# A change to a kernel

A Trainium2 kernel in Tile for eight cores. Each change is traced through the code before it is run; then its result is given, and at the end why.

## The inputs

From the reference program:

~~~python
kernel_name = 'mk_adaln_d1_jaxref_r4_824275'
~~~

The reference program's inputs, by name, type and shape, before any split over the cores:

~~~text
L0_attn_x: bfloat16 [8, 512, 256]
L0_attn_W_attn: bfloat16 [256, 768]
L0_attn_b_attn: bfloat16 [768]
L0_attn_W_proj: bfloat16 [256, 256]
L0_attn_b_proj: bfloat16 [256]
L0_attn_bias_table: bfloat16 [32, 16]
L0_ffn_Wg: bfloat16 [8, 256]
L0_ffn_W1: bfloat16 [8, 512, 256]
L0_ffn_b1: bfloat16 [8, 512]
L0_ffn_A1: bfloat16 [8, 16, 256]
L0_ffn_B1: bfloat16 [8, 512, 16]
L0_ffn_W2: bfloat16 [8, 256, 512]
L0_ffn_b2: bfloat16 [8, 256]
L0_ffn_A2: bfloat16 [8, 16, 512]
L0_ffn_B2: bfloat16 [8, 256, 16]
L0_ffn_W3: bfloat16 [8, 512, 256]
L0_ffn_b3: bfloat16 [8, 512]
L0_ffn_A3: bfloat16 [8, 16, 256]
L0_ffn_B3: bfloat16 [8, 512, 16]
L0_c: bfloat16 [8, 256]
L0_wmod: bfloat16 [256, 1536]
~~~

## The kernel

This version passes the check below. Lines that stand in the diff are not repeated here, as marked.

~~~python
import math
import numpy as np
import concourse.bass as bass
from concourse import mybir
from concourse.kernels.custom_comms.operand import DstId, remote_transfer
from concourse.libnrt import PhysicalAddress, get_dma_mask_from_physical, logical_to_physical_core_id
_AX = ("core_a", "core_b", "hbm")
F32 = mybir.dt.float32
FR = mybir.dt.float32r
BF = mybir.dt.bfloat16
U32 = mybir.dt.uint32
AF = mybir.ActivationFunctionType
ALU = mybir.AluOpType
T = 512
NE = 8
GROUPS = [list(range(8))]
def input_shard_spec():
    s = {"L0_attn_x": (_AX, None, None), "L0_c": (_AX, None)}
    for n in ("W1", "A1", "B1", "W2", "A2", "B2", "W3", "A3", "B3"):
        s["L0_ffn_" + n] = (_AX, None, None)
    return s
def _bucket_diff():
    d = np.arange(384) - 127
    rp = np.maximum(d, 0)
    big = 16 + (np.log(np.maximum(rp, 1).astype(np.float32) / 16) / math.log(8) * 16).astype(np.int32)
    b = np.where(rp < 16, rp, np.minimum(big, 31))
    m = np.zeros((32, 384), np.float32)
    m[b, np.arange(384)] = 1.0
    m[31] -= 1.0
    return m
def kernel(tc, ins, outs):
    nc = tc.nc
    V, S, G, PE, SP = nc.vector, nc.scalar, nc.gpsimd, nc.tensor, nc.sync
# ... lines 34 to 54 stand in the diff
            return PS.tile([128, 512], F32, name="y", tag="y")
        def ps_m():
            return PS.tile([128, 512], F32, name="m", tag="m")
        def ct(shape, dt, name):
            return C.tile(shape, dt, name=name)
        att_pool = tc.sbuf_pool(name="att", bufs=1)
# ... lines 61 to 108 stand in the diff
        b2 = ct([8, 256], BF, "b2")
# ... lines 110 to 131 stand in the diff
            rs = ct([128, 4], F32, name + "rs")
            for tb in range(4):
                V.bn_stats(out=st[:, tb, :], in_=src[:, tb, :])
                V.bn_aggr(out=mv[:, tb, :], in_=st[:, tb, :])
            V.tensor_scalar(rs[:], mv[:, :, 1], 1e-5, None, ALU.add)
# ... lines 137 to 147 stand in the diff
        V.reciprocal(sg[:], sg[:])
        sl = ct([128, 2], F32, "sl")
        V.tensor_tensor(sl[:], sg[:], c_sb[:], ALU.mult)
# ... lines 151 to 192 stand in the diff
        S.activation(bex[:], bps[0:16, 0:384], AF.Exp)
        V.memset(bex[:, 0:127], 0.0)
        SP.dma_start(out=vec_d[:, :], in_=bex[:])
        E = at([128, 16, 256], F32, "E")
        base = vec_d[:, :]
# ... lines 198 to 242 stand in the diff
        lbT = at([16, 1280], BF, "lbT")
        V.tensor_copy(lbT[:], btp[:, 0:1280])
        mine = at([128, 3072], BF, "mine")
        for wi, (w, off) in enumerate(((w1, 0), (w3, 1))):
            for k in range(2):
                p = ps_m()
                for hb in range(4):
                    PE.matmul(p[:, 128 * hb:128 * hb + 128], w[:, hb, 128 * k:128 * k + 128], idb[:],
                              start=(hb == 0), stop=False, skip_group_check=True)
                PE.matmul(p[:], la[:, 256 * wi + 128 * k:256 * wi + 128 * k + 128], lbT[:, 512 * wi:512 * wi + 512],
                          start=False, stop=True, skip_group_check=True)
                o = mine[:, off * 1024 + 512 * k: off * 1024 + 512 * k + 512]
                (V.tensor_copy if k else S.copy)(o, p[:])
        for hh in range(2):
            p = ps_m()
            for h2 in range(2):
                hb = 2 * hh + h2
                for db in range(2):
                    PE.matmul(p[:, 256 * h2 + 128 * db:256 * h2 + 128 * db + 128], w2[:, db, 128 * hb:128 * hb + 128],
                              idb[:], start=(h2 == 0 and db == 0), stop=False, skip_group_check=True)
                PE.matmul(p[:, 256 * h2:256 * h2 + 256], la[:, 512 + 128 * hb:512 + 128 * hb + 128],
                          lbT[:, 1024:1280], start=False, stop=(h2 == 1), skip_group_check=True)
            (V.tensor_copy if hh else S.copy)(mine[:, 2048 + 512 * hh:2048 + 512 * hh + 512], p[:])
        every = ct([128, 8, 3072], BF, "every")
        with tc.collective(replica_groups=GROUPS, shared_outs=[every[:]], sems=1) as cc:
# ... lines 268 to 273 stand in the diff
        V.tensor_copy(b13c[:], b13p[:, 0:64])
        wgp = PS.tile([128, 1024], BF, name="mb", tag="m")
        for k in range(2):
# ... lines 277 to 375 stand in the diff
        def mt(shape, dt, name):
            return M.tile(shape, dt, name=name)
        mv2, rs2 = layernorm_stats(x1, "l2")
        xn2 = mt([128, 4, 256], F32, "xn2")
        for tb in range(4):
            V.tensor_scalar(xn2[:, tb, :], x1[:, tb, :], mv2[:, tb, 0:1], rs2[:, tb:tb + 1], ALU.subtract, ALU.mult)
# ... lines 382 to 388 stand in the diff
            V.tensor_scalar(h2f[:, k, :], h2p[:, k, :], cb(k), sb_(k), ALU.mult, ALU.add)
            S.activation(h2b[:, k, :], h2p[:, k, :], AF.Identity, scale=cb(k), bias=sb_(k))
        lgp = ps_m()
        for tb in range(4):
            for k in range(2):
                PE.matmul(lgp[:, 8 * tb:8 * tb + 8], h2f[:, k, 128 * tb:128 * tb + 128], wgT[:, k, :],
                          start=(k == 0), stop=(k == 1))
        lg = mt([128, 4, 8], F32, "lg")
        V.tensor_copy(lg[:], lgp[:, 0:32].rearrange("p (a e) -> p a e", a=4))
        m8 = mt([128, 4, 8], F32, "m8")
        i8 = ct([128, 4, 8], U32, "i8")
        for tb in range(4):
            V.max(m8[:, tb, :], lg[:, tb, :])
            V.max_index(i8[:, tb, :], m8[:, tb, :], lg[:, tb, :])
        wgt = ct([128, 4, 2], F32, "wgt")
        V.tensor_tensor(wgt[:, :, 1], m8[:, :, 1], m8[:, :, 0], ALU.subtract)
        S.activation(wgt[:, :, 1], wgt[:, :, 1], AF.Exp)
        V.tensor_scalar(wgt[:, :, 0], wgt[:, :, 1], 1.0, None, ALU.add)
        V.reciprocal(wgt[:, :, 0], wgt[:, :, 0])
        V.tensor_tensor(wgt[:, :, 1], wgt[:, :, 1], wgt[:, :, 0], ALU.mult)
        idx = ct([128, 4, 2], F32, "idx")
        V.tensor_copy(idx[:], i8[:, :, 0:2])
# ... lines 411 to 422 stand in the diff
        for a in range(2):
            p = ps_y()
            for t2 in range(2):
                PE.matmul(p[:, 256 * t2:256 * t2 + 256], gT[:, 128 * (2 * a + t2):128 * (2 * a + t2) + 128], b2[:],
                          start=True, stop=True)
            V.tensor_copy(acc[:, 2 * a:2 * a + 2, :].rearrange("p a d -> p (a d)"), p[:])
        oall = M.tile([128, 8, 1024], BF, name="oall")
        G.memset(oall[:], 0.0)
        for e in range(NE):
            gT_e = M.tile([128, 4, T], BF, name="ge", tag="ge", bufs=2)
            for hb in range(4):
                hp = ps_s()
                for w in range(2):
                    for k in range(2):
                        o = 1024 * w + 512 * k + 128 * hb
                        PE.matmul(hp[:, w, :], every[:, e, o:o + 128], h2b[:, k, :], start=(k == 0), stop=(k == 1))
                a1 = M.tile([128, T], BF, name="a1", tag="a1", bufs=3)
                S.activation(a1[:], hp[:, 0, :], AF.Silu, bias=b13c[:, 4 * e + hb:4 * e + hb + 1])
                V.scalar_tensor_tensor(gT_e[:, hb, :], hp[:, 1, :], b13c[:, 32 + 4 * e + hb:33 + 4 * e + hb], a1[:],
                                       ALU.add, ALU.mult)
            for a in range(2):
                p = (ps_y if a else ps_m)()
                for t2 in range(2):
                    tb = 2 * a + t2
                    for hb in range(4):
                        PE.matmul(p[:, 256 * t2:256 * t2 + 256], gT_e[:, hb, 128 * tb:128 * tb + 128],
                                  every[:, e, 2048 + 256 * hb:2048 + 256 * hb + 256], start=(hb == 0), stop=(hb == 3))
                for t2 in range(2):
                    tb = 2 * a + t2
                    V.scalar_tensor_tensor(acc[:, tb, :], p[:, 256 * t2:256 * t2 + 256], gate[:, tb, e:e + 1],
                                           acc[:, tb, :], ALU.mult, ALU.add)
        o_sb = mt([128, 4, 256], BF, "o_sb")
        ob = o_sb[:].rearrange("p a d -> p (a d)")
        V.tensor_tensor(acc[:], acc[:], gb.unsqueeze(1).broadcast_to((128, 4, 256)), ALU.mult)
        V.tensor_tensor(o_sb[:], acc[:], x1[:], ALU.add)
        NCH = 2
        CW = 1024 // NCH
        with tc.collective(replica_groups=GROUPS, shared_outs=[oall[:]], sems=NCH) as cc:
            for arm in tc.SwitchCoreId([mybir.EngineType.Pool], n=128):
                first = arm.logical - arm.logical % 8
                rank = arm.logical % 8
                src_p = int(arm) % 128
                dst_p = logical_to_physical_core_id(first, arm.node_id_4, trn_type="TRN2")
                pa = PhysicalAddress.from_phys(dst_p)
                mask = get_dma_mask_from_physical(src_p, dst_p)
                for ch in range(NCH):
                    cc.remote_dma_fused([remote_transfer(
                        dst_ids=[DstId(rid=pa.rid, pnc=pa.pnc)], dma_engine_mask=mask, remote_sem=cc.sems[ch].sem,
                        src=ob[:, CW * ch:CW * ch + CW], dst=oall[:, rank, CW * ch:CW * ch + CW])])
                if rank == 0:
                    for ch in range(NCH):
                        tot = sum(bin(get_dma_mask_from_physical(
                            logical_to_physical_core_id(first + r, arm.node_id_4, trn_type="TRN2"), dst_p)).count("1")
                            for r in range(8))
                        cc.wait_inc(cc.sems[ch], tot, acquire=[oall[:, :, CW * ch:CW * ch + CW]])
        for ch in range(NCH):
            for r in range(8):
                (SP if r % 2 else S).dma_start(
# ... lines 481 to 483 stand in the diff
~~~

## The check

Each version is built for the chip and then run in the instruction-level simulator with its race detector on. The run must end, and the outputs must be finite and agree with the reference within bounds. A version can fail by a data race, a semaphore race, a deadlock, NaN or inf, wrong values, a read of memory that it has not written, or a refusal by the build. The simulator fills memory that was never written with NaN and refuses most reads of bytes that still belong to an earlier tile. Tile gives a tile its slot at its first write; tiles of one tag take their slots in the order in which the code first writes them, while other ready work may be reordered; a deadlock over slots is found when the kernel is built.

## Change 1, to the kernel above

~~~diff
--- before.py
+++ after.py
@@ -34,21 +34,21 @@
     I = {k.replace("L0_", ""): v for k, v in ins.items()}
     import ml_dtypes
     oh_d = nc.inline_tensor(_bucket_diff().astype(ml_dtypes.bfloat16), name="c_bucket")
-    idt_np = np.eye(128, dtype=np.float32)
-    id_d = nc.inline_tensor(idt_np, name="c_ident")
-    idb_d = nc.inline_tensor(idt_np.astype(ml_dtypes.bfloat16), name="c_identb")
-    msk_np = np.zeros((128, 8), np.float32)
+    cst_np = np.zeros((128, 144), np.float32)
+    cst_np[:, 0:128] = np.eye(128)
     for p in range(128):
-        msk_np[p, (p // 16) % 2] = 0.25
-        msk_np[p, 4 + p // 32] = 1.0 if p % 32 == 16 else 0.0
-    msk_d = nc.inline_tensor(msk_np, name="c_mask")
-    io_d = nc.inline_tensor(np.tile(np.arange(8, dtype=np.float32), (128, 1)), name="c_iota")
+        cst_np[p, 128 + (p // 16) % 2] = 0.25
+        cst_np[p, 132 + p // 32] = 1.0 if p % 32 == 16 else 0.0
+    cst_np[:, 136:144] = np.arange(8)
+    cst_d = nc.inline_tensor(cst_np, name="c_const")
     vec_d = nc.dram_tensor("vecbias", [16, 384], F32)
+    ET = mybir.EngineType
     with (
         tc.sbuf_pool(name="cst", bufs=1) as C,
         tc.sbuf_pool(name="wrk", bufs=2) as W,
-        tc.psum_pool(name="ps", bufs=2) as PS,
     ):
+        ps_pool = tc.psum_pool(name="ps", bufs=2)
+        PS = ps_pool.__enter__()
         def ps_s():
             return PS.tile([128, 2, 512], F32, name="s", tag="s")
         def ps_y():
@@ -61,48 +61,58 @@
         A = att_pool.__enter__()
         def at(shape, dt, name):
             return A.tile(shape, dt, name=name)
+        S.preload_act_table_set("natural_log_exp_and_others")
+        c_sb = ct([128, 2], BF, "c_sb")
+        S.dma_start(out=c_sb[:], in_=I["c"][0].rearrange("(k p) -> p k", p=128))
         x_sb = ct([128, 4, 256], BF, "x_sb")
         SP.dma_start(out=x_sb[:], in_=I["attn_x"][0].rearrange("(tb p) d -> p tb d", p=128))
-        c_sb = ct([128, 2], BF, "c_sb")
-        S.dma_start(out=c_sb[:], in_=I["c"][0].rearrange("(k p) -> p k", p=128), )
-        idf = ct([128, 128], F32, "idf")
-        SP.dma_start(out=idf[:], in_=id_d[:, :])
-        idb = ct([128, 128], BF, "idb")
-        S.dma_start(out=idb[:], in_=idb_d[:, :])
-        wm = at([128, 2, 1536], BF, "wm")
-        SP.dma_start(out=wm[:], in_=I["wmod"][:, :].rearrange("(k p) o -> p k o", p=128))
         wa = at([128, 2, 768], BF, "wa")
         S.dma_start(out=wa[:], in_=I["attn_W_attn"][:, :].rearrange("(k p) o -> p k o", p=128))
-        msk = ct([128, 8], F32, "msk")
-        SP.dma_start(out=msk[:], in_=msk_d[:, :])
-        ba6 = ct([6, 128], BF, "ba6")
-        S.dma_start(out=ba6[:], in_=I["attn_b_attn"][:].rearrange("(o p) -> o p", p=128))
         tbl = ct([32, 16], BF, "tbl")
         SP.dma_start(out=tbl[:], in_=I["attn_bias_table"][:, :])
         oh = at([32, 384], BF, "oh")
         SP.dma_start(out=oh[:], in_=oh_d[:, :])
-        rows = ct([1, 512], BF, "rows")
-        SP.dma_start(out=rows[0:1, 0:256], in_=I["attn_b_attn"][512:768].unsqueeze(0))
-        SP.dma_start(out=rows[0:1, 256:512], in_=I["attn_b_proj"][:].unsqueeze(0))
+        wmv = I["wmod"][:, :].rearrange("(k p) o -> p k o", p=128)
+        wm = at([128, 2, 1536], BF, "wm")
+        SP.dma_start(out=wm[:, :, 0:512], in_=wmv[:, :, 0:512])
+        cst = ct([128, 144], F32, "cst")
+        SP.dma_start(out=cst[:], in_=cst_d[:, :])
+        idf, msk, io8 = cst[:, 0:128], cst[:, 128:136], cst[:, 136:144]
+        ba6 = ct([6, 128], BF, "ba6")
+        SP.dma_start(out=ba6[:], in_=I["attn_b_attn"][:].rearrange("(o p) -> o p", p=128))
+        rows = ct([1, 256], BF, "rows")
+        SP.dma_start(out=rows[:], in_=I["attn_b_attn"][512:768].unsqueeze(0))
+        w1 = A.tile([128, 4, 256], BF, name="w1", tag="w1")
+        SP.dma_start(out=w1[:], in_=I["ffn_W1"][0].rearrange("(hb p) d -> p hb d", p=128))
+        w3 = A.tile([128, 4, 256], BF, name="w3", tag="w3")
+        SP.dma_start(out=w3[:], in_=I["ffn_W3"][0].rearrange("(hb p) d -> p hb d", p=128))
+        w2 = at([128, 2, 512], BF, "w2")
+        SP.dma_start(out=w2[:], in_=I["ffn_W2"][0].rearrange("(db p) h -> p db h", p=128))
+        la = at([16, 1024], BF, "la")
+        SP.dma_start(out=la[:, 0:256], in_=I["ffn_A1"][0])
+        SP.dma_start(out=la[:, 256:512], in_=I["ffn_A3"][0])
+        SP.dma_start(out=la[:, 512:1024], in_=I["ffn_A2"][0])
+        lb = at([128, 10, 16], BF, "lb")
+        SP.dma_start(out=lb[:, 0:4, :], in_=I["ffn_B1"][0].rearrange("(hb p) r -> p hb r", p=128))
+        SP.dma_start(out=lb[:, 4:8, :], in_=I["ffn_B3"][0].rearrange("(hb p) r -> p hb r", p=128))
+        SP.dma_start(out=lb[:, 8:10, :], in_=I["ffn_B2"][0].rearrange("(db p) r -> p db r", p=128))
+        SP.dma_start(out=wm[:, :, 512:1536], in_=wmv[:, :, 512:1536])
+        vp = at([128, 4, 16, 128], FR, "vp")
+        vp6 = vp[:].rearrange("q i (b j p) c -> q i b j p c", b=2, j=4, p=2)
+        G.memset(vp[:].bitcast(F32), 0.0)
+        for j in range(4):
+            for b in range(2):
+                G.memset(vp6[:, :, b, j, :, 32 * j + 16:32 * j + 17].bitcast(F32), 1.0)
+        ones_r = ct([1, 128], FR, "ones_r")
+        G.memset(ones_r[:].bitcast(F32), 1.0)
         wp = at([128, 4, 256], BF, "wp")
         G.memset(wp[:], 0.0)
+        wpv = I["attn_W_proj"][:, :].rearrange("(b j p d) o -> j b d p o", b=2, j=4, p=2)
         for j in range(4):
-            SP.dma_start(out=wp[32 * j:32 * j + 16, :, :],
-                         in_=I["attn_W_proj"][:, :].rearrange("(g j d) o -> j d g o", j=4, d=16)[j])
-        w1 = at([128, 4, 256], BF, "w1")
-        S.dma_start(out=w1[:], in_=I["ffn_W1"][0].rearrange("(hb p) d -> p hb d", p=128))
-        w3 = at([128, 4, 256], BF, "w3")
-        S.dma_start(out=w3[:], in_=I["ffn_W3"][0].rearrange("(hb p) d -> p hb d", p=128))
-        w2 = at([128, 2, 512], BF, "w2")
-        S.dma_start(out=w2[:], in_=I["ffn_W2"][0].rearrange("(db p) h -> p db h", p=128))
-        la = at([16, 1024], BF, "la")
-        S.dma_start(out=la[:, 0:256], in_=I["ffn_A1"][0])
-        S.dma_start(out=la[:, 256:512], in_=I["ffn_A3"][0])
-        S.dma_start(out=la[:, 512:1024], in_=I["ffn_A2"][0])
-        lb = at([128, 10, 16], BF, "lb")
-        S.dma_start(out=lb[:, 0:4, :], in_=I["ffn_B1"][0].rearrange("(hb p) r -> p hb r", p=128))
-        S.dma_start(out=lb[:, 4:8, :], in_=I["ffn_B3"][0].rearrange("(hb p) r -> p hb r", p=128))
-        S.dma_start(out=lb[:, 8:10, :], in_=I["ffn_B2"][0].rearrange("(db p) r -> p db r", p=128))
+            for b in range(2):
+                SP.dma_start(out=wp[32 * j:32 * j + 16, 2 * b:2 * b + 2, :], in_=wpv[j, b])
+        bpb = at([128, 256], BF, "bpb")
+        SP.dma_start(out=bpb[:], in_=I["attn_b_proj"][:].unsqueeze(0).broadcast_to((128, 256)))
         b13 = at([64, 128], BF, "b13")
         SP.dma_start(out=b13[0:32, :], in_=I["ffn_b1"][:, :].rearrange("e (hb p) -> (e hb) p", p=128))
         SP.dma_start(out=b13[32:64, :], in_=I["ffn_b3"][:, :].rearrange("e (hb p) -> (e hb) p", p=128))
@@ -110,22 +120,6 @@
         SP.dma_start(out=b2[:], in_=I["ffn_b2"][:, :])
         wg = ct([8, 256], BF, "wg")
         SP.dma_start(out=wg[:], in_=I["ffn_Wg"][:, :])
-        io8 = ct([128, 8], F32, "io8")
-        SP.dma_start(out=io8[:], in_=io_d[:, :])
-        idr = ct([128, 128], FR, "idr")
-        V.tensor_copy(idr[:], idf[:])
-        selL = ct([128, 4], FR, "selL")
-        V.tensor_copy(selL[:], msk[:, 4:8])
-        vp = at([128, 4, 16, 128], FR, "vp")
-        G.memset(vp[:].bitcast(F32), 0.0)
-        for j in range(4):
-            G.memset(vp[:, :, j::4, 32 * j + 16:32 * j + 17].bitcast(F32), 1.0)
-        ones_r = ct([1, 128], FR, "ones_r")
-        G.memset(ones_r[:].bitcast(F32), 1.0)
-        wa_r = at([128, 2, 768], FR, "wa_r")
-        G.tensor_copy(wa_r[:], wa[:])
-        bv_r = ct([1, 256], FR, "bv_r")
-        V.tensor_copy(bv_r[:], rows[0:1, 0:256])
         def layernorm_stats(src, name):
             st = ct([128, 4, 6], F32, name + "st")
             mv = ct([128, 4, 2], F32, name + "mv")
@@ -137,11 +131,6 @@
             S.activation(rs[:], rs[:], AF.Ln)
             S.activation(rs[:], rs[:], AF.Exp, scale=-0.5)
             return mv, rs
-        mv1, rs1 = layernorm_stats(x_sb, "l1")
-        xn = A.tile([128, 4, 256], FR, name="xn", tag="xn")
-        for tb in range(4):
-            V.tensor_scalar(xn[:, tb, :], x_sb[:, tb, :], mv1[:, tb, 0:1], rs1[:, tb:tb + 1],
-                            ALU.subtract, ALU.mult)
         sg = ct([128, 2], F32, "sg")
         S.activation(sg[:], c_sb[:], AF.Exp, scale=-1.0)
         V.tensor_scalar(sg[:], sg[:], 1.0, None, ALU.add)
@@ -151,42 +140,6 @@
         shl = ct([128, 2, 2], BF, "shl")
         V.tensor_copy(shl[:, :, 0], sl[:])
         V.tensor_tensor(shl[:, :, 1], sl[:], shl[:, :, 0], ALU.subtract)
-        shb = at([128, 2, 2, 128], BF, "shb")
-        V.tensor_copy(shb[:], shl[:].unsqueeze(3).broadcast_to((128, 2, 2, 128)))
-        mps = ps_m()
-        cols = [0, 1, 3, 4]
-        for a, blk in enumerate(cols):
-            for m in range(2):
-                o = 2 * (2 * a + m)
-                for k in range(2):
-                    PE.matmul(mps[:, o:o + 2], wm[:, k, blk * 256 + m * 128: blk * 256 + m * 128 + 128],
-                              shl[:, k, :], start=(k == 0), stop=(k == 1))
-        mcol = ct([128, 8], F32, "mcol")
-        mcs = ct([128, 16], F32, "mcs")
-        V.tensor_copy(mcs[:], mps[:, 0:16])
-        mc2 = mcs[:].rearrange("p (a t) -> p a t", t=2)
-        V.tensor_tensor(mcol[:], mc2[:, :, 0], mc2[:, :, 1], ALU.add)
-        V.tensor_scalar(mcol[:, 2:4], mcol[:, 2:4], 1.0, None, ALU.add)
-        V.tensor_scalar(mcol[:, 6:8], mcol[:, 6:8], 1.0, None, ALU.add)
-        sa = lambda k: mcol[:, k:k + 1]
-        ca = lambda k: mcol[:, 2 + k:3 + k]
-        sb_ = lambda k: mcol[:, 4 + k:5 + k]
-        cb = lambda k: mcol[:, 6 + k:7 + k]
-        gps = ps_m()
-        for a, blk in enumerate((2, 5)):
-            n = 0
-            for k in range(2):
-                for hl in range(2):
-                    PE.matmul(gps[:, a * 256:a * 256 + 256], shb[:, k, hl, :],
-                              wm[:, k, blk * 256:blk * 256 + 256], start=(n == 0), stop=(n == 3))
-                    n += 1
-        gab = ct([128, 512], F32, "gab")
-        gsg = ct([128, 512], F32, "gsg")
-        V.tensor_scalar(gab[:], gps[:], -0.25, None, ALU.min)
-        V.scalar_tensor_tensor(gsg[:], gps[:], 0.25, gab[:], ALU.max, ALU.subtract)
-        V.scalar_tensor_tensor(gsg[:], gps[:], 0.0, gsg[:], ALU.is_ge, ALU.mult)
-        V.tensor_tensor(gab[:], gab[:], gsg[:], ALU.add)
-        ga, gb = gab[:, 0:256], gab[:, 256:512]
         bps = ps_m()
         PE.matmul(bps[0:16, 0:384], tbl[:], oh[:], start=True, stop=True)
         bex = ct([16, 384], F32, "bex")
@@ -198,45 +151,78 @@
         for q in range(4):
             src = bass.AP(tensor=base.tensor, offset=384 * 4 * q, ap=[[1, 128], [384, 4], [1, 256]])
             SP.dma_start(out=E[:, 4 * q:4 * q + 4, :], in_=src)
+        mv1, rs1 = layernorm_stats(x_sb, "l1")
+        idr = ct([128, 128], FR, "idr")
+        V.tensor_copy(idr[:], idf)
+        idb = ct([128, 128], BF, "idb")
+        V.tensor_copy(idb[:], idf)
+        xn = A.tile([128, 4, 256], FR, name="xn", tag="xn")
+        for tb in range(4):
+            V.tensor_scalar(xn[:, tb, :], x_sb[:, tb, :], mv1[:, tb, 0:1], rs1[:, tb:tb + 1],
+                            ALU.subtract, ALU.mult)
+        wa_r = at([128, 2, 768], FR, "wa_r")
+        S.copy(wa_r[:], wa[:])
+        mps = ps_m()
+        mcs = ct([128, 16], F32, "mcs")
+        mcol = ct([128, 8], F32, "mcol")
+        def mod_cols(a0, blks):
+            for a, blk in enumerate(blks):
+                for m in range(2):
+                    o = 2 * (2 * (a0 + a) + m)
+                    for k in range(2):
+                        PE.matmul(mps[:, o:o + 2], wm[:, k, blk * 256 + m * 128: blk * 256 + m * 128 + 128],
+                                  shl[:, k, :], start=(k == 0), stop=(k == 1))
+            V.tensor_copy(mcs[:, 4 * a0:4 * a0 + 8], mps[:, 4 * a0:4 * a0 + 8])
+            mc2 = mcs[:].rearrange("p (a t) -> p a t", t=2)[:, 2 * a0:2 * a0 + 4, :]
+            V.tensor_tensor(mcol[:, 2 * a0:2 * a0 + 4], mc2[:, :, 0], mc2[:, :, 1], ALU.add)
+            V.tensor_scalar(mcol[:, 2 * a0 + 2:2 * a0 + 4], mcol[:, 2 * a0 + 2:2 * a0 + 4], 1.0, None, ALU.add)
+        mod_cols(0, (0, 1))
+        sa = lambda k: mcol[:, k:k + 1]
+        ca = lambda k: mcol[:, 2 + k:3 + k]
+        sb_ = lambda k: mcol[:, 4 + k:5 + k]
+        cb = lambda k: mcol[:, 6 + k:7 + k]
         hps = ps_s()
         for tb in range(4):
             for k in range(2):
                 PE.matmul(hps[:, k, 128 * tb:128 * tb + 128], xn[:, tb, 128 * k:128 * k + 128], idr[:],
                           start=True, stop=True)
         hT = A.tile([128, 2, T], FR, name="hT", tag="hT")
-        V.tensor_scalar(hT[:, 0, :], hps[:, 0, :], ca(0), sa(0), ALU.mult, ALU.add)
-        S.activation(hT[:, 1, :], hps[:, 1, :], AF.Identity, scale=ca(1), bias=sa(1))
         hTr = at([128, 2, T], FR, "hTr")
+        rev = lambda ap: ap.rearrange("p (i c) -> p i c", i=4)[:, :, ::-1]
         for k in range(2):
-            G.tensor_copy(hTr[:, k, :].rearrange("p (i c) -> p i c", i=4),
-                          hT[:, k, :].bitcast(F32).rearrange("p (i c) -> p i c", i=4)[:, :, ::-1])
+            V.tensor_scalar(hT[:, k, :], hps[:, k, :], ca(k), sa(k), ALU.mult, ALU.add)
+            S.activation(hTr[:, k, :].rearrange("p (i c) -> p i c", i=4), rev(hps[:, k, :]), AF.Identity,
+                         scale=ca(k), bias=sa(k))
         bqp = PS.tile([128, 1024], BF, name="mb", tag="m")
         PE.transpose(bqp[:, 0:6], ba6[:], idb[0:6, 0:6])
         bqk = ct([128, 6], F32, "bqk")
         V.tensor_copy(bqk[:], bqp[:, 0:6])
-        qm = [[None, None], [None, None]]
-        kT = [None, None]
-        for b in range(2):
+        bv_r = ct([1, 256], FR, "bv_r")
+        V.tensor_copy(bv_r[:], rows[:])
+        qm = [[at([128, T], FR, f"qm{p}{b}") for b in range(2)] for p in range(2)]
+        kT = [at([128, T], FR, f"kT{b}") for b in range(2)]
+        def qk_proj(b):
             pq = ps_y()
             for k in range(2):
                 PE.matmul(pq[:], wa_r[:, k, 256 + 128 * b:256 + 128 * b + 128], hTr[:, k, :], start=(k == 0), stop=(k == 1))
-            kT[b] = at([128, T], FR, f"kT{b}")
             S.activation(kT[b][:], pq[:], AF.Identity, bias=bqk[:, 2 + b:3 + b])
             pq = ps_y()
             for k in range(2):
                 PE.matmul(pq[:], wa_r[:, k, 128 * b:128 * b + 128], hT[:, k, :], start=(k == 0), stop=(k == 1))
             for p in range(2):
-                qm[p][b] = at([128, T], FR, f"qm{p}{b}")
                 V.tensor_scalar(qm[p][b][:], pq[:], bqk[:, b:b + 1], msk[:, p:p + 1], ALU.add, ALU.mult)
+        qk_proj(0)
         pv = ps_s()
         for tb in range(4):
             o = pv[:, tb // 2, (tb % 2) * 256:(tb % 2) * 256 + 256]
             for k in range(2):
                 PE.matmul(o, hTr[:, k, 128 * tb:128 * tb + 128], wa_r[:, k, 512:768], start=(k == 0), stop=False)
             PE.matmul(o, ones_r[:], bv_r[:], start=False, stop=True)
-        pv5 = pv[:].rearrange("p a (c g j d) -> p (a c) g j d", c=2, j=4, d=16)
-        for j in range(4):
-            (V.tensor_copy if j % 2 else S.copy)(vp[:, :, j::4, 32 * j:32 * j + 16], pv5[:, :, :, j, :])
+        pv6 = pv[:].rearrange("q a (c b j p d) -> q (a c) b j p d", c=2, b=2, j=4, p=2, d=16)
+        for b in range(2):
+            for j in range(4):
+                (V.tensor_copy if j % 2 else S.copy)(vp6[:, :, b, j, :, 32 * j:32 * j + 16], pv6[:, :, b, j, :, :])
+        qk_proj(1)
         btp = PS.tile([16, 2048], BF, name="sb", tag="s")
         for i in range(10):
             PE.transpose(btp[:, 128 * i:128 * i + 128], lb[:, i, :], idb[:])
@@ -268,6 +254,19 @@
             (recv,) = cc.sems
             inc = cc.remote_dma_broadcast_einops(every[:], mine[:], remote_sem=recv, repeat="R p f -> S p R f")
             cc.wait_inc(recv, inc, acquire=[every[:]])
+        mod_cols(2, (3, 4))
+        shb = at([128, 2, 2, 128], BF, "shb")
+        G.tensor_copy(shb[:], shl[:].unsqueeze(3).broadcast_to((128, 2, 2, 128)))
+        gps = ps_m()
+        for a, blk in enumerate((2, 5)):
+            n = 0
+            for k in range(2):
+                for hl in range(2):
+                    PE.matmul(gps[:, a * 256:a * 256 + 256], shb[:, k, hl, :],
+                              wm[:, k, blk * 256:blk * 256 + 256], start=(n == 0), stop=(n == 3))
+                    n += 1
+        gab = ct([128, 512], F32, "gab")
+        S.copy(gab[:], gps[:])
         b13p = PS.tile([128, 1024], BF, name="mb", tag="m")
         PE.transpose(b13p[:, 0:64], b13[:], idb[0:64, 0:64])
         b13c = ct([128, 64], F32, "b13c")
@@ -277,99 +276,139 @@
             PE.transpose(wgp[:, 8 * k:8 * k + 8], wg[:, 128 * k:128 * k + 128], idb[0:8, 0:8])
         wgT = ct([128, 2, 8], F32, "wgT")
         V.tensor_copy(wgT[:], wgp[:, 0:16].rearrange("p (k e) -> p k e", k=2))
-        wp_r = ct([128, 4, 256], FR, "wp_r")
-        G.tensor_tensor(wp_r[:], wp[:], ga.unsqueeze(1).broadcast_to((128, 4, 256)), ALU.mult)
-        bp_r = ct([1, 256], FR, "bp_r")
-        V.tensor_tensor(bp_r[:], rows[0:1, 256:512], gab[0:1, 0:256], ALU.mult)
+        ps_pool.__exit__(None, None, None)
+        ap_pool = tc.psum_pool(name="psa", bufs=1)
+        PA = ap_pool.__enter__()
         yn2 = [A.tile([128, 2, T], FR, name=f"yn{a}", tag=t) for a, t in enumerate(("xn", "hT"))]
         yn = [yn2[Q // 2][:, Q % 2, :] for Q in range(4)]
-        units = []
-        for Q in range(4):
-            hd = [4 * Q + j for j in range(4)]
-            for a in (0, 1):
-                units.append((Q, 0, [(0, gi, h, 0, 512) for gi, h in enumerate((hd[a], hd[a + 2]))], a))
-            units.append((Q, 2, [(2, i // 2, hd[i], 256 * (i % 2), 256) for i in (0, 2, 1, 3)], 0))
-            for a in (0, 1):
-                hs = (hd[a], hd[a + 2])
-                units.append((Q, 1, [(3, gi, h, 384, 128) for gi, h in enumerate(hs)] +
-                              [(1, gi, h, 0, 384) for gi, h in enumerate(hs)], a))
-        NU = len(units)
+        wp_r = ct([128, 4, 256], FR, "wp_r")
+        x1b = ct([128, 4, 256], F32, "x1b")
+        ga, gb = gab[:, 0:256], gab[:, 256:512]
+        def gate_signs():
+            gsg = A.tile([128, 512], F32, name="gsg", tag="w1")
+            gmn = A.tile([128, 512], F32, name="gmn", tag="w3")
+            G.tensor_scalar(gmn[:], gab[:], -0.25, None, ALU.min)
+            G.tensor_scalar(gsg[:], gab[:], 0.25, None, ALU.max)
+            G.tensor_tensor(gsg[:], gsg[:], gmn[:], ALU.subtract)
+            G.tensor_scalar(gab[:], gab[:], 0.0, None, ALU.is_ge)
+            G.tensor_tensor(gsg[:], gsg[:], gab[:], ALU.mult)
+            G.tensor_tensor(gab[:], gmn[:], gsg[:], ALU.add)
+        def gate_fold():
+            G.tensor_tensor(wp_r[:], wp[:], ga.unsqueeze(1).broadcast_to((128, 4, 256)), ALU.mult)
+        def gate_resid():
+            t = at([128, 256], F32, "bpg")
+            G.tensor_tensor(t[:], bpb[:], ga, ALU.mult)
+            G.tensor_tensor(x1b[:], x_sb[:], t[:].unsqueeze(1).broadcast_to((128, 4, 256)), ALU.add)
+        pairs = []
+        for b in range(2):
+            for p in range(2):
+                for i in (0, 1):
+                    pairs.append((b, p, i))
+                if p == 0:
+                    pairs.append((b, None, 2))
+        NP = len(pairs)
         yps, pts, later = {}, {}, {}
         def defer(n, fn):
             later.setdefault(n, []).append(fn)
         def qk_exp_mult(n):
-            Q, kind, un, a = units[n]
-            sp = ps_s()
-            for (i, gi, h, o, w) in un:
-                g, p = (h % 8) // 2, h % 2
-                PE.matmul(sp[:, gi, o:o + w], kT[Q // 2][32 * g:32 * g + 32, 128 * i:128 * i + 128],
-                          qm[p][Q // 2][32 * g:32 * g + 32, 128 * i:512], start=True, stop=True)
-            pt = W.tile([128, 2, 512], FR, name="pt", tag="pt", bufs=4)
-            pts[n] = pt
-            ptf = pt[:].bitcast(F32)
-            S.activation(pt[:], sp[:], AF.Exp)
-            if kind == 2:
-                Eq = E[:, 4 * Q:4 * Q + 4, :].rearrange("p (a h) c -> p a (h c)", a=2)
-                G.tensor_tensor(pt[:, 1, :], ptf[:, 1, :], Eq[:, 1, :], ALU.mult)
-                V.tensor_tensor(pt[:, 0, :], ptf[:, 0, :], Eq[:, 0, :], ALU.mult)
-                return
-            Eh = E[:, 4 * Q + a:4 * Q + a + 3:2, :]
-            if kind == 1:
-                G.tensor_tensor(pt[:, :, 384:512], ptf[:, :, 384:512], Eh[:, :, 0:128], ALU.mult)
-            V.tensor_tensor(pt[:, :, 0:256], ptf[:, :, 0:256], Eh, ALU.mult)
-        def pv_unit(n):
-            Q, kind, un, a = units[n]
-            if Q not in yps:
-                yps[Q] = ps_y()
-            pt = pts.pop(n)
-            un = sorted(un, key=lambda x: (x[0] == 3, x[2] % 4 >= 2))
-            for q, (i, gi, h, o, w) in enumerate(un):
-                PE.matmul(yps[Q][:, 128 * i:512], vp[:, i, h, :], pt[:, gi, o:o + w],
-                          start=(n % 5 == 0 and q == 0), stop=(n % 5 == 4 and q == len(un) - 1), skip_group_check=True)
-        def post(Q, n):
+            b, p, kind = pairs[n]
+            sps = [PA.tile([128, 2, 512], F32, name="s", tag="s", bufs=3) for _ in range(2)]
+            def qk(g, par, i, o, w):
+                PE.matmul(sps[g // 2][:, g % 2, o:o + w], kT[b][32 * g:32 * g + 32, 128 * i:128 * i + 128],
+                          qm[par][b][32 * g:32 * g + 32, 128 * i:512], start=True, stop=True)
+            for (i, o, w) in {0: [(0, 0, 512)], 1: [(3, 384, 128), (1, 0, 384)], 2: [(2, 0, 256), (2, 256, 256)]}[kind]:
+                for g in range(4):
+                    qk(g, o // 256 if kind == 2 else p, i, o, w)
+            for u in range(2):
+                pt = W.tile([128, 2, 512], FR, name="pt", tag="pt", bufs=4)
+                pts[n, u] = pt
+                ptf = pt[:].bitcast(F32)
+                S.activation(pt[:], sps[u][:], AF.Exp)
+                h0 = 8 * b + 4 * u
+                if kind == 2:
+                    Eq = E[:, h0:h0 + 4, :].rearrange("p (a h) c -> p a (h c)", a=2)
+                    G.tensor_tensor(pt[:, 1, :], ptf[:, 1, :], Eq[:, 1, :], ALU.mult)
+                    V.tensor_tensor(pt[:, 0, :], ptf[:, 0, :], Eq[:, 0, :], ALU.mult)
+                    continue
+                Eh = E[:, h0 + p:h0 + p + 3:2, :]
+                if kind == 1:
+                    G.tensor_tensor(pt[:, :, 384:512], ptf[:, :, 384:512], Eh[:, :, 0:128], ALU.mult)
+                V.tensor_tensor(pt[:, :, 0:256], ptf[:, :, 0:256], Eh, ALU.mult)
+        def pv_unit(n, u):
+            b, p, kind = pairs[n]
+            pt = pts.pop((n, u))
+            for par in ((0, 1) if p is None else (p,)):
+                if (b, par) not in yps:
+                    yps[b, par] = PA.tile([128, 512], F32, name="y", tag="y", bufs=2)
+            if kind == 0:
+                todo = [(p, 0, 0, 512)]
+            elif kind == 1:
+                todo = [(p, 1, 0, 384), (p, 3, 384, 128)]
+            else:
+                todo = [(0, 2, 0, 256), (1, 2, 256, 256)]
+            for (par, i, o, w) in todo:
+                for gi in range(2):
+                    g = 2 * u + gi
+                    first, last = seen.setdefault((b, par), [0, 16])
+                    seen[b, par][0] += 1
+                    PE.matmul(yps[b, par][:, 128 * i:512], vp[:, i, 8 * b + 2 * g + par, :], pt[:, gi, o:o + w],
+                              start=(first == 0), stop=(first == 15), skip_group_check=True)
+        seen = {}
+        def post(b, p):
             st = {}
+            Q = 2 * b + p
+            y = yps[b, p]
             def f0():
                 st["ysb"] = W.tile([128, T], FR, name="ysb", tag="ysb")
-                V.tensor_copy(st["ysb"][:], yps[Q][:])
+                V.tensor_copy(st["ysb"][:], y[:])
             def f1():
-                st["lps"] = ps_m()
                 for tb in range(4):
-                    PE.matmul(st["lps"][:, 4 * tb:4 * tb + 4], st["ysb"][:, 128 * tb:128 * tb + 128], selL[:],
+                    PE.matmul(y[:, 4 * tb:4 * tb + 4], st["ysb"][:, 128 * tb:128 * tb + 128], selL[:],
                               start=True, stop=True)
                 rl = W.tile([128, 16], F32, name="rl", tag="rl")
-                V.reciprocal(rl[:], st["lps"][:, 0:16])
+                V.reciprocal(rl[:], y[:, 0:16])
                 st["rb"] = W.tile([128, 16, 32], FR, name="rb", tag="rb")
                 V.tensor_copy(st["rb"][:], rl[:].unsqueeze(2).broadcast_to((128, 16, 32)))
             def f2():
-                st["rps"] = ps_m()
                 for tb in range(4):
-                    PE.matmul(st["rps"][:, 128 * tb:128 * tb + 128],
+                    PE.matmul(y[:, 128 * tb:128 * tb + 128],
                               st["rb"][:, 4 * tb:4 * tb + 4, :].rearrange("p a b -> p (a b)"), idr[:],
                               start=True, stop=True)
-                V.tensor_tensor(yn[Q], st["ysb"][:].bitcast(F32), st["rps"][:], ALU.mult)
-            for d, f in ((0, f0), (1, f1), (2, f2)):
-                defer(n + d, f)
-        ET = mybir.EngineType
+                V.tensor_tensor(yn[Q], st["ysb"][:].bitcast(F32), y[:], ALU.mult)
+            return f0, f1, f2
+        selL = ct([128, 4], FR, "selL")
+        V.tensor_copy(selL[:], msk[:, 4:8])
+        def finished(n, now):
+            b, p, kind = pairs[n]
+            if kind == 1 and p == 1 or kind == 2:
+                for d, f in enumerate(post(b, 1 if kind == 1 else 0)):
+                    defer(now + d, f)
         with tc.manual_schedule(engines={ET.PE, ET.Activation, ET.DVE, ET.Pool}):
-            for n in range(NU + 6):
-                if n < NU:
+            for n in range(NP + 2):
+                if n < NP:
                     qk_exp_mult(n)
-                if 0 <= n - 3 < NU:
-                    pv_unit(n - 3)
-                    if (n - 3) % 5 == 4:
-                        post((n - 3) // 5, n)
+                if 0 <= n - 2:
+                    pv_unit(n - 2, 1)
+                    finished(n - 2, n)
+                if 0 <= n - 1 < NP:
+                    pv_unit(n - 1, 0)
                 for f in later.pop(n, []):
                     f()
+                for k, f in ((0, gate_signs), (3, gate_fold), (5, gate_resid)):
+                    if n == k:
+                        f()
             for n in sorted(later):
                 for f in later[n]:
                     f()
-        x1 = ct([128, 4, 256], F32, "x1")
+        ap_pool.__exit__(None, None, None)
+        ps_pool = tc.psum_pool(name="psm", bufs=2)
+        PS = ps_pool.__enter__()
+        x1 = x1b
         for tb in range(4):
             p = ps_m()
             for Q in range(4):
-                PE.matmul(p[:, 0:256], yn[Q][:, 128 * tb:128 * tb + 128], wp_r[:, Q, :], start=(Q == 0), stop=False)
-            PE.matmul(p[:, 0:256], ones_r[:], bp_r[:], start=False, stop=True)
-            V.tensor_tensor(x1[:, tb, :], p[:, 0:256], x_sb[:, tb, :], ALU.add)
+                PE.matmul(p[:, 0:256], yn[Q][:, 128 * tb:128 * tb + 128], wp_r[:, Q, :], start=(Q == 0), stop=(Q == 3))
+            V.tensor_tensor(x1[:, tb, :], p[:, 0:256], x1b[:, tb, :], ALU.add)
         att_pool.__exit__(None, None, None)
         moe_pool = tc.sbuf_pool(name="moe", bufs=1)
         M = moe_pool.__enter__()
@@ -382,7 +421,7 @@
         h2p = ps_s()
         for tb in range(4):
             for k in range(2):
-                PE.transpose(h2p[:, k, 128 * tb:128 * tb + 128], xn2[:, tb, 128 * k:128 * k + 128], idf[:])
+                PE.transpose(h2p[:, k, 128 * tb:128 * tb + 128], xn2[:, tb, 128 * k:128 * k + 128], idf)
         h2f = mt([128, 2, T], F32, "h2f")
         h2b = mt([128, 2, T], BF, "h2b")
         for k in range(2):
@@ -411,12 +450,12 @@
         gate = mt([128, 4, 8], F32, "gate")
         g2 = mt([128, 4, 8], F32, "g2")
         for tb in range(4):
-            V.tensor_scalar(gate[:, tb, :], io8[:], idx[:, tb, 0:1], wgt[:, tb, 0:1], ALU.is_equal, ALU.mult)
-            V.tensor_scalar(g2[:, tb, :], io8[:], idx[:, tb, 1:2], wgt[:, tb, 1:2], ALU.is_equal, ALU.mult)
+            V.tensor_scalar(gate[:, tb, :], io8, idx[:, tb, 0:1], wgt[:, tb, 0:1], ALU.is_equal, ALU.mult)
+            V.tensor_scalar(g2[:, tb, :], io8, idx[:, tb, 1:2], wgt[:, tb, 1:2], ALU.is_equal, ALU.mult)
         V.tensor_tensor(gate[:], gate[:], g2[:], ALU.add)
         gtp = ps_m()
         for tb in range(4):
-            PE.transpose(gtp[0:8, 128 * tb:128 * tb + 128], gate[:, tb, :], idf[:])
+            PE.transpose(gtp[0:8, 128 * tb:128 * tb + 128], gate[:, tb, :], idf)
         gT = mt([8, T], BF, "gT")
         V.tensor_copy(gT[:], gtp[0:8, :])
         acc = mt([128, 4, 256], F32, "acc")
@@ -481,3 +520,4 @@
                     out=outs[0][r].rearrange("(tb p) d -> p tb d", p=128)[:, 2 * ch:2 * ch + 2, :],
                     in_=oall[:, r, CW * ch:CW * ch + CW].rearrange("p (tb d) -> p tb d", d=256))
         moe_pool.__exit__(None, None, None)
+        ps_pool.__exit__(None, None, None)
~~~

### Trace

1. The diff, hunk by hunk.
 - Constants: `c_ident`, `c_identb`, `c_mask`, `c_iota` become one `cst` [128,144]; the PSUM pool is entered by hand as `ps_pool`.
 - Loads are reordered. `w1` and `w3` get tags in `att`, `wm` is loaded in two pieces, `vp` is viewed as `vp6`, and `bpb` is new.
 - The `io8`, `idr`, `selL`, `wa_r` and `bv_r` lines move, as do the layernorm and modulation blocks. `mod_cols` is called twice on one `mps` (tag m).
 - `hTr` is written by ScalarE straight from `hps`; `qk_proj` is called twice around `pv`.
 - After the first collective: `mod_cols(2, ...)`, `shb`, `gps`, `gab`.
 - Attention: pool `psa`, tags s (bufs 3) and y (bufs 2); pairs replace units; `post` works inside `y`; gate work moves to GpSimd; `x1` becomes `x1b`.
 - Tail: `idf` and `io8` are APs, and the pool `psm` is closed.

2. Constants. `idf, msk, io8 = cst[:, 0:128], cst[:, 128:136], cst[:, 136:144]`: column 128+(p//16)%2 holds 0.25, 132+p//32 holds the selector, and 136 to 143 hold 0..7. `msk[:, 4:8]` is columns 132 to 135. The slices agree with their readers, and `idb` is now a cast of `idf` made before `bqp`.

3. `vp6`. Head index is b*8 + j*2 + p. The ones go at 32j+16 and the values at 32j..32j+15. `pv_unit` reads `vp[:, i, 8 * b + 2 * g + par, :]` with g as j. `wpv[j, b]` has shape [16 d, 2 p, 256] and lands in `wp[..., 2*b:2*b+2, :]`, which matches Q = 2b+p. The layout is consistent.

4. Does the long-lived `mps` starve tag m? There are two slots. `bps` ends before `mps` needs much; `bqp` and the `ps_m()` tiles of the weight merge cycle through the other slot. The second `mod_cols` writes a tile already placed, and its matmuls read only `wm` and `shl`. Its `start=True` clears written-bits in the bank, but columns 0 to 7 were finished groups and data survives the clear (the Trainium skill's PSUM page says that only bits are cleared). No fault there.

5. New GpSimd operands. `gate_signs` reads `gab`, which `S.copy(gab[:], gps[:])` put in SBUF; `gsg` and `gmn` are 2048 bytes in the slots of `w1` and `w3` (4*256*2 = 2048), whose readers are the merge matmuls. `gate_fold` and `gate_resid` read `wp`, `bpb`, `x_sb`, `ga`. None is in PSUM, so GpSimd may touch them. `gate_signs` at n=0 precedes `gate_fold` at n=3 and `gate_resid` at n=5. `x1b` is written at n=5 and read after the loop.

6. PSUM space. `psa`: s is 2 banks by 3, y is 1 bank by 2, so 8 banks of 8. `psm` opens after `ap_pool.__exit__`. It fits exactly.

7. Scores. For kind 0, head g writes `sps[g // 2][:, g % 2, 0:512]`, so each of four row groups has its own bank. For kind 1, g writes columns 384:512 and then 0:384 of its own bank. For kind 2, g writes 0:256 and 256:512 of its own bank. Within one pair two row tiles never share a bank, so the collision between row tiles that the skill's PSUM page describes does not arise there.

8. Group counts. The pair list is 0 (0,0,0), 1 (0,0,1), 2 (0,None,2), 3 (0,1,0), 4 (0,1,1), 5 (1,0,0), 6 (1,0,1), 7 (1,None,2), 8 (1,1,0), 9 (1,1,1); NP = 10. For `(0,0)`: pair 0 gives 2 units * 2 = 4 matmuls, pair 1 gives 8, pair 2 gives 4. The sum of 16 agrees with `first == 15`. The first is i=0, covering 0:512, so later narrower ones accumulate.

9. Is a y slot free when the third y tile is first written? The trips:
 - n=1: `pv_unit(0, 0)` first writes y(0,0), slot one.
 - n=3: `pv_unit(2, 0)` covers both parities and first writes y(0,1), slot two.
 - n=4: `pv_unit(2, 1)`, then `finished(2, 4)`; kind 2 defers `post(0, 0)` as f0 at 4, f1 at 5, f2 at 6.
 - n=6: `qk_exp_mult(6)`, `pv_unit(4, 1)`, `finished(4, 6)`, then `pv_unit(5, 0)`, and only afterwards `for f in later.pop(n, []): f()`, which runs f2 of (0,0).
 Pair 5 is (1,0,0), so `pv_unit(5, 0)` makes and first writes y(1,0).

10. What holds the slots then? f2 still does `PE.matmul(y[:, 128 * tb:...])` and `V.tensor_tensor(yn[Q], ..., y[:], ALU.mult)` on y(0,0), so slot one is held until f2's DVE read. y(0,1) is held by its post at n=6, 7, 8. Both slots are taken when the matmul of y(1,0) stands next on PE.

11. Could f2 run ahead? The loop stands in `with tc.manual_schedule(engines={ET.PE, ET.Activation, ET.DVE, ET.Pool})`, which by its name and engine list keeps the written order on PE and DVE. f2's matmuls come after `pv_unit(5, 0)` on PE: the matmul of y(1,0) needs y(0,0) released, the release needs f2, and f2 is behind that matmul. The body of `manual_schedule` is not printed; were PE work free to move, f2 could overtake and the cycle would vanish. The old `post` read `yps[Q]` only in f0 and used `ps_m()` for f1 and f2, so its y slot came free early. The in-place `y` is what lengthens the hold by two trips.

12. The same pattern recurs at n=8: `pv_unit(7, 0)` first writes y(1,1), while f2 of y(0,1) is popped later in that trip.

13. Tag s: two tiles per pair with 3 slots. The second tile of pair n needs the first of pair n-1 released, and that needs only its `Exp`, already written. Tag pt: 4 slots; at n, pt(n,0) replaces pt(n-2,0), read at n-1, and pt(n,1) replaces pt(n-2,1), read by `pv_unit(n - 2, 1)` at trip n after `qk_exp_mult(n)`. The Exp of (n,1) on ScalarE waits for a PE matmul that follows the `qk` matmuls of n, and those wait only on earlier `Exp`s. No cycle: for n=2, pv(0,1) needs pt(0,1) only, and the pv matmuls do not need pt(2,1).

14. Weighing. Layout, counts, banks and GpSimd operands hold. The y slot at n=6 is a cycle on every schedule that keeps PE's written order, and it is found when the kernel is built, before any value is computed. The forecast is a deadlock over slots of tag y; the remaining doubt is how strictly the schedule block orders PE.

Verdict before the run: it deadlocks (chance of passing: 23 in 100).

### Result

The version deadlocked.

~~~text
concourse.bass_interp.DeadlockException: Deadlock detected!
Tile y_569 (needed by I-570, InstMatmult from kernel.py::354) is waiting for a slot of tag 'y' (without tag= or offset=, a tile's tag is its name) of pool 'psa' (bufs=2); all of that tag's slots are held by y_443, y_486.
If the tiles on a line above must be live at the same time, raise bufs= for their tag or give some of them another tag.
Core 0, ins I-571, InstMatmult from kernel.py::354 deadlocked waiting for instruction I-570, InstMatmult from kernel.py::354 to start in instruction I-571
Core 0, ins I-572, InstMatmult from kernel.py::374 deadlocked waiting for instruction I-571, InstMatmult from kernel.py::354 to start in instruction I-572
Core 0, ins I-573, InstMatmult from kernel.py::374 deadlocked waiting for instruction I-572, InstMatmult from kernel.py::374 to start in instruction I-573
Core 0, ins I-574, InstMatmult from kernel.py::374 deadlocked waiting for instruction I-573, InstMatmult from kernel.py::374 to start in instruction I-574
Core 0, ins I-576, InstTensorTensor from kernel.py::377 deadlocked waiting for instruction I-573, InstMatmult from kernel.py::374 to complete in instruction I-576
Core 0, ins I-576, InstTensorTensor from kernel.py::377 deadlocked waiting for instruction I-574, InstMatmult from concourse/kerne
~~~

## Trying a fix

Steps 9 to 11 found it: y_569 is y(1,0), y_443 and y_486 are y(0,0) and y(0,1), and I-576 is the read of f2 behind I-570. The cut message adds nothing else. The deferred functions must precede `pv_unit(n - 1, 0)`, which mends step 12 too.

~~~diff
--- before.py
+++ after.py
@@ -391,8 +391,8 @@
                     pv_unit(n - 2, 1)
                     finished(n - 2, n)
+                for f in later.pop(n, []):
+                    f()
                 if 0 <= n - 1 < NP:
                     pv_unit(n - 1, 0)
-                for f in later.pop(n, []):
-                    f()
                 for k, f in ((0, gate_signs), (3, gate_fold), (5, gate_resid)):
                     if n == k:
~~~

At n=6, f2 of (0,0) now precedes the first matmul of y(1,0); at n=8, f2 of (0,1) precedes that of y(1,1). The order of all `pv_unit` calls is unchanged, so the 16 counts hold. Tag pt keeps its release order: pt(n-1,0) is still read in trip n, before the scores of n+1. PSUM space is unchanged. The remaining risk is a numeric fault or race that the deadlock hid. Chance of passing: 84 in 100.

The patched version passed the check.

The run confirms that popping the deferred functions before `pv_unit(n - 1, 0)` ends the deadlock and that no second fault lay behind it in the check; the patched version was not run on a chip. The patch cures the fault and keeps the in-place `post`. It gives up having the matmuls of `pv_unit(n - 1, 0)` on PE ahead of f1 and f2, which can wait for DVE. `bufs=2` on tag s, with more y slots, is another place to try; it was not run.

## Why change 1 failed

A slot comes free only after its tile's last reader, so neither that reader nor anything it waits for may itself wait for the first write of the tile that takes the slot. In a fixed engine order, everything written behind that first write on its engine waits for it. Here the reader is the DVE multiply of f2, and the matmuls it needs stand behind that write on PE. This is Tile's slot rule together with the order that `manual_schedule` keeps. The starting kernel popped its deferred functions late too, but its `post` read `yps[Q]` only in f0, in the trip that ended the accumulation, and used `ps_m()` afterwards.

On a chip. The build stops while the instructions are being ordered, so no program exists and nothing reaches a chip.

The trace in hindsight. Steps 9 and 10 decided it and hold: two y slots, a third y tile at n=6, and f2 of (0,0) written after `pv_unit(5, 0)`.

Step 11 rested on a guess about the unprinted body of `manual_schedule`. The message settles it: each f2 matmul that it lists as waiting waits for the PE instruction in front of it to start, so the PE order was kept.

Step 12 named a second blockage at n=8. The build stopped before that, so it was not shown by a run. The patched version does not have it, since f2 of (0,1) is popped before `pv_unit(7, 0)`.

To carry over. When a change lengthens the hold on a tile inside a fixed engine order, for instance by reusing an accumulator in place, list the tile's last reader and the first write of the later tile of its tag that needs its slot. Check that neither the reader nor anything it waits for stands behind that write on the write's engine, or waits for it by another way. A reader that is only written later, on another engine and with no such wait, is safe, as with tag pt in step 13.
